# A change to a kernel

A Trainium2 kernel in raw Bass. Each change is traced through the code before it is run; then its result is given, and at the end why.

## The inputs

From the reference program:

~~~python
kernel_name = 'mk_gnn_resnorm_d4_gnn_r8_d2a9d0'
~~~

The reference program's inputs, by name, type and shape:

~~~text
x: float32 [512, 512]
src: int32 [16384]
dst: int32 [16384]
edge_weight: float32 [16384]
L0_gnn_Wqkv: float32 [1536, 512]
L0_gnn_bqkv: float32 [1536]
L0_gnn_Wo: float32 [512, 512]
L0_gnn_bo: float32 [512]
L0_gnn_W1: float32 [512, 512]
L0_gnn_b1: float32 [512]
L0_gnn_g1: float32 [512]
L0_gnn_beta1: float32 [512]
L0_gnn_g2: float32 [512]
L0_gnn_beta2: float32 [512]
L1_gnn_wc: float32 [512, 512]
L1_gnn_wn: float32 [512, 512]
L1_gnn_bias: float32 [512]
L2_gnn_Wq: float32 [512, 512]
L2_gnn_bq: float32 [512]
L2_gnn_Wk: float32 [512, 512]
L2_gnn_bk: float32 [512]
L2_gnn_Wv: float32 [512, 512]
L2_gnn_bv: float32 [512]
L2_gnn_Wo: float32 [512, 512]
L2_gnn_bo: float32 [512]
L2_gnn_W1: float32 [512, 1024]
L2_gnn_b1: float32 [1024]
L2_gnn_W2: float32 [1024, 512]
L2_gnn_b2: float32 [512]
L2_gnn_g1: float32 [512]
L2_gnn_be1: float32 [512]
L2_gnn_g2: float32 [512]
L2_gnn_be2: float32 [512]
L3_gnn_W: float32 [512, 1024]
L3_gnn_b: float32 [512]
~~~

## The kernel

This version passes the check below. Parts that the changes do not touch are left out, as marked.

~~~python
import concourse.bass as bass
from concourse import mybir
from contextlib import ExitStack
FP32 = mybir.dt.float32
BF16 = mybir.dt.bfloat16
FP16 = mybir.dt.float16
I32 = mybir.dt.int32
ALU = mybir.AluOpType
ACT = mybir.ActivationFunctionType
AX = mybir.AxisListType
P = 128
N = 512
D = 512
NB = N // P
H = 8
HD = D // H
E_ = 16384
NT = E_ // P
NG = NT // 2
WIN = 32
NWIN = N // WIN
GI = 4
NI = NG // GI
CH = 2 * GI
CODE = 18
ROWS = CODE + 3
BIT = 16.0
PAIRS = NG // 2
EARLY = 3 * NI // 4
NEG = -1000000000.0
EPS = 1e-05
SCALE = HD ** -0.5
R = 4
NU = 2 * NB
UN = N // 2
STAT_SLOTS = 4
UNIT_HEADS = [0, 2, 1, 3, 4, 6, 5, 7]
def beside_scatter():
    return [[("S", 2 * (c // NB), c % NB), ("S", 2 * (c // NB) + 1, c % NB)] for c in range(NI)]
def ring_order():
    order = []
    def add(stage, index, engine):
        order.append(((stage,) + tuple(index), engine))
    for b in range(NB):
        add("QT", (b,), "A")
    for b in range(NB):
        add("KT", (b,), "A")
    for b in range(NB):
        add("V", (b,), "A")
    for names in beside_scatter():
        for name in names:
            add(name[0], name[1:], "A")
# ... lines 53 to 107 left out
ORDER = ring_order()
POS = {name: k for k, (name, _) in enumerate(ORDER)}
EMPTIED = {}
# ... lines 111 to 114 left out
def gnn_program(nc, a, out):
    ctx = ExitStack()
    with ctx:
        def sb(name, shape, dt=FP32):
            return ctx.enter_context(nc.sbuf_tensor(name, shape, dt))
        def sem(name):
            return ctx.enter_context(nc.semaphore(name))
        X = sb("X", [P, NB, D])
        HH = sb("HH", [P, NB, D])
        RB = sb("RB", [P, NB, D])
        QB = sb("QB", [P, NB, N])
        KB = sb("KB", [P, NB, N])
        VB = sb("VB", [P, NB, D])
        WA = sb("WA", [P, 4, NB, D])
        XT = WA[:, 3, :, :]
        WB = sb("WB", [P, NB, D])
        WC = sb("WC", [P, NB, D])
        A_SD = sb("A_SD", [P, NB, N])
        W_SD = sb("W_SD", [P, NB, N])
        G = sb("G", [P, E_])
        probs = G[:, :].rearrange("p (k n) -> p k n", n=N)
        wqk2 = G[:, 0:4096].rearrange("p (w k n) -> p w k n", w=2, k=NB)
        wcn = G[:, 8192:12288].rearrange("p (w k n) -> p w k n", w=2, k=NB)
        w22 = G[:, 12288:16384].rearrange("p (k n) -> p k n", k=2 * NB)
        sT = G[:, 0:8192].rearrange("p (s h n) -> p s h n", s=4, h=H)
        top = G[:, 8192:8448]
        sum_tree = G[:, 9216:11264].rearrange("p (s h n) -> p s h n", s=2, h=4)
        share = G[:, 11264:11520]
        NADJ = HH
        FT = WA[:, 1:3, :, :].rearrange("p w f n -> p (w f) n")
        w3 = G[:, 0:4096].rearrange("p (w k n) -> p w k n", w=2, k=NB)
        A_DS = WA[:, 0, :, :]
        B_DS = WA[:, 1, :, :]
        probsT = [XT, WA[:, 2, :, :]]
        vec = sb("vec", [P, 9, D])
        col = sb("col", [P, 6, NB])
        q0s = sb("q0s", [P, 2, NB])
        ident = sb("ident", [P, P])
        ones_row = sb("ones_row", [1, P])
        eps = sb("eps", [P, 1])
        st = sb("st", [P, STAT_SLOTS, 8])
        mv = sb("mv", [P, STAT_SLOTS, 2])
        sd = sb("sd", [P, STAT_SLOTS, 1])
        rstd = sb("rstd", [P, STAT_SLOTS, 1])
        nmax = sb("nmax", [P, H * NB])
        row_sums = sb("row_sums", [P, H * NB])
        inverse_sums = sb("inverse_sums", [P, H * NB])
        cnt_s = sb("cnt_s", [P, NB])
        cnt_d = sb("cnt_d", [P, NB])
        rc = sb("rc", [P, 2, NB])
        base_row = sb("base_row", [1, NG + 8])
        base_i = sb("base_i", [1, NG], I32)
        packed_i = sb("packed_i", [1, NI], I32)
        window_i = sb("window_i", [1, NWIN], I32)
        wide_i = sb("wide_i", [1, 1], I32)
        row = sb("row", [1, 4 * P])
        hf = HH[:, :, :].rearrange("p b n -> p (b n)")
        src_i = hf[:, 0:128].bitcast(I32)
        dst_i = hf[:, 128:256].bitcast(I32)
# ... lines 174 to 181 left out
        column_key = hf[:, 1472:1536].bitcast(BF16)
        last_weight = hf[:, 1536:1664]
        mm = hf[:, 1664:1666]
        base_bc = hf[:, 1666:1666 + NG]
        lo_i = hf[:, 1730:1858].bitcast(I32)
        hi_i = hf[:, 1858:1986].bitcast(I32)
# ... lines 188 to 198 left out
        def slots(w):
            return w.rearrange("p (s q n j) -> p s q n j", s=2, q=GI, j=2)
# ... lines 201 to 204 left out
        def src_hot_of(c):
            return early_hot[c // 8][:, c % 8, :, :, :] if c < EARLY else src_hot[:, c % 2, :, :, :]
        src_wide = slots(WB[:, :, :].rearrange("p b n -> p (b n)"))
        cnt_g = hf[:, 256:768].rearrange("p (q b n) -> p q b n", q=GI, b=NB)
        bank_all = ctx.enter_context(nc.psum_tensor("banks", [P, 4, 512], FP32))
        bank = [bank_all[:, i, :] for i in range(4)]
        ring_all = ctx.enter_context(nc.psum_tensor("ring", [P, R, 512], FP32))
# ... lines 212 to 215 left out
        def load_sem(name):
            loads[name] = sem("ld_" + name)
            return loads[name]
        ring_full = sem("ring_full")
        act_emptied = sem("act_emptied")
        dve_emptied = sem("dve_emptied")
# ... lines 222 to 230 left out
        dst_hot_ready = sem("dst_hot_ready")
        weight_hot_ready = sem("weight_hot_ready")
        src_wide_ready = sem("src_wide_ready")
        tile_ranges = sem("tile_ranges")
# ... lines 235 to 244 left out
        group_full = sem("group_full")
        count_ready = sem("count_ready")
        bias_cleared = sem("bias_cleared")
        group_folded = sem("group_folded")
        group_added = sem("group_added")
# ... lines 250 to 277 left out
        def wait_emptied(eng, name):
            engine, count = EMPTIED[name]
            eng.wait_ge(act_emptied if engine == "A" else dve_emptied, count)
        def wait_full(eng, name):
            eng.wait_ge(ring_full, POS[name] + 1)
        def bank_of(name):
            return ring[POS[name] % R]
        def src_hot_at(c):
            return (early_ready, c + 1) if c < EARLY else (src_hot_ready, c + 1 - EARLY)
        def blocks(w):
            return w.rearrange("(k p) n -> p k n", p=P)
# ... lines 289 to 297 left out
            def load(name, dst, src):
                sp.dma_start(dst, src).then_inc(loads[name], 16)
            def load_vector(name):
                load(name, vec[:, slot[name], :], a[name].partition_broadcast(P))
# ... lines 302 to 331 left out
                load_vector(v)
            wait_full(sp, ("V2", NB - 1))
            load("w12a", WC[:, :, :], blocks(a["w12"][:, 0:D]))
            sp.wait_ge(out_full, 2 * NB)
            load("w3a", w3[:, 0, :, :], blocks(a["w3"][0:D, :]))
            load("w3b", w3[:, 1, :, :], blocks(a["w3"][D:2 * D, :]))
            for b in range(NB):
                sp.wait_ge(h_ready, 2 * NB + b + 1)
                sp.dma_start(out[b * P:(b + 1) * P, :], HH[:, b, :]).then_inc(out_stored, 16)
            sp.wait_ge(out_stored, 16 * NB)
        @block.gpsimd
        def _(pool):
            steps = [0]
            def link(ins):
                steps[0] += 1
                ins.then_inc(pool_step, 1)
                pool.wait_ge(pool_step, steps[0])
            link(pool.memset(ident[:, :], 0.0))
            pool.affine_select(out=ident[:, :], in_=ident[:, :], compare_op=ALU.not_equal, fill=1.0, base=0,
                               pattern=[[-1, P]], channel_multiplier=1).then_inc(consts, 1)
            pool.memset(code_l.rearrange("p t k -> p (t k)").bitcast(FP32).rearrange("p (t k) -> p t k", k=16)[:, :, 9:16], 0.0)
            link(pool.memset(code_r.rearrange("p t k -> p (t k)").bitcast(FP32).rearrange("p (t k) -> p t k", k=16)[:, :, 9:16],
                             0.0))
            pool.wait_ge(edges_float, 2)
            pool.memset(ones_row[:, :], 1.0).then_inc(consts, 1)
            pool.memset(eps[:, :], EPS).then_inc(consts, 1)
            pool.wait_ge(consts, 1)
            pool.tensor_copy(ident_16[:, :], ident[:, :]).then_inc(consts, 1)
            def column(code, k):
                return code[:, :, k].rearrange("p (g j i) -> p g j i", j=2, i=4)
            pool.memset(code_l[:, :, CODE], 1.0).then_inc(consts, 1)
            pool.memset(code_l[:, :, CODE + 2], 1.0).then_inc(consts, 1)
            pool.memset(code_r[:, :, CODE + 1], 1.0).then_inc(consts, 1)
            pool.memset(code_r[:, :, CODE + 2], -CODE * BIT * BIT).then_inc(consts, 1)
            pool.iota(column(code_l, CODE + 1), pattern=[[0, NT // 8], [-P, 2], [0, 4]], base=0, channel_multiplier=-1,
                      allow_small_or_imprecise_dtypes=True).then_inc(consts, 1)
            pool.iota(column(code_r, CODE), pattern=[[0, NT // 8], [P, 2], [0, 4]], base=0, channel_multiplier=1,
                      allow_small_or_imprecise_dtypes=True).then_inc(consts, 1)
            pool.iota(iota_2[:, :, :], pattern=[[1, P], [0, 2]], base=0, channel_multiplier=0,
                      allow_small_or_imprecise_dtypes=True).then_inc(consts, 1)
            pool.wait_ge(code_ready, 2)
            pool.memset(A_SD[:, :, :], 0.0).then_inc(zeroed, 1)
            link(pool.memset(W_SD[:, :, :], NEG))
            for b in range(NB):
                pool.affine_select(out=W_SD[:, b, :], in_=W_SD[:, b, :], compare_op=ALU.not_equal, fill=0.0,
                                   base=b * P, pattern=[[-1, N]], channel_multiplier=1).then_inc(diag_set, 1)
            pool.iota(window_i[:, :], pattern=[[WIN, NWIN]], base=0, channel_multiplier=0).then_inc(zeroed, 1)
            def add_counts(g, q, base):
                pool.wait_ge(count_ready, g + 1)
                pool.wait_ge(group_added, g + GI)
                win = A_SD[:, :, bass.ds(base, WIN)]
                pool.tensor_tensor(win, win, cnt_g[:, q, :, :], ALU.add).then_inc(group_added, 1)
            pool.wait_ge(base_ready, 1)
            pool.wait_ge(zeroed, 2)
            pool.engine_nop().then_inc(group_added, GI)
            wide = pool.value_load(wide_i[0:1, 0:1], min_val=0, max_val=1)
            with pool.If(wide < 1):
                with pool.Fori(0, NI) as i:
                    for q in range(GI):
                        base = pool.value_load(base_i[0:1, bass.ds(i * GI + q, 1)], min_val=0, max_val=N - WIN)
                        add_counts(i * GI + q, q, base)
            with pool.Else():
                with pool.Fori(0, NWIN) as w:
                    with pool.Fori(0, NI) as i:
                        for q in range(GI):
                            base = pool.value_load(window_i[0:1, bass.ds(w, 1)], min_val=0, max_val=N - WIN)
                            add_counts(w * NG + i * GI + q, q, base)
            pool.engine_nop().then_inc(count_built, 1)
            pool.wait_ge(loads["bv0"], 16)
            for b in range(NB):
                wait_emptied(pool, ("V", b))
                pool.tensor_tensor(VB[:, b, :], VB[:, b, :], vec[:, slot["bv0"], :], ALU.add).then_inc(values_ready, 1)
            def resid(out_, x_, vector):
                pool.tensor_tensor(out_, x_, vec[:, slot[vector], :], ALU.add).then_inc(resid_ready, 1)
# ... lines 406 to 411 left out
            for b in range(NB):
                resid(QB[:, b, :], X[:, b, :], "be20")
            pool.wait_ge(loads["b10"], 16)
            for b in range(NB):
# ... lines 416 to 448 left out
        def _(act):
# ... lines 450 to 453 left out
            def evac(name, dst, bias=None, scale=1.0, func=ACT.Identity, src=None):
                wait_full(act, name)
                src = bank_of(name)[:, :] if src is None else src(bank_of(name))
                if bias is None:
                    ins = act.activation(dst, src, ACT.Copy, scale=scale)
                else:
                    ins = act.activation(dst, src, func, bias=bias, scale=scale)
                ins.then_inc(act_emptied, 1)
            def turned(name, dst, b):
                evac(name, dst[:, :, b * P:(b + 1) * P], src=lambda t: t[:, :].rearrange("p (k n) -> p k n", k=NB))
            n_std = [0]
            def std():
                act.wait_ge(stats_ready, n_std[0] + 1)
                k = n_std[0] % STAT_SLOTS
                act.activation(sd[:, k, :], mv[:, k, 1:2], ACT.Sqrt, bias=eps[:, :]).then_inc(std_ready, 1)
                n_std[0] += 1
            def norms_ahead(b, n):
                for _ in range(n if b + 1 < NB else 0):
                    std()
            for r in range(4):
                act.wait_ge(codes_turned, 2 * r + 2)
                act.activation(rows_r[:, r * 1024:(r + 1) * 1024], turned_codes[1], ACT.Copy).then_inc(rows_r_ready, 1)
            for b in range(NB):
                evac(("QT", b), QB[:, b, :], bias=q0s[:, 0, b:b + 1], scale=SCALE)
            for b in range(NB):
                evac(("KT", b), KB[:, b, :], bias=col[:, 1, b:b + 1])
            for b in range(NB):
                evac(("V", b), VB[:, b, :])
            def widen(slot_, hot_, ready, lap):
                act.wait_ge(*ready)
                if lap is not None:
                    act.wait_ge(group_full, lap)
                act.activation(src_wide[:, slot_, :, :, :], hot_,
                               ACT.Copy).then_inc(src_wide_ready, 1)
            def take_beside(name):
                k = name[1] * NB + name[2]
                act.wait_ge(pair_full, PAIRS)
                evac(name, probs[:, k, :])
            def take_counts(g, q):
                act.wait_ge(group_full, g + 1)
                act.wait_ge(group_added, g + 1)
                act.activation(cnt_g[:, q, :, :], group_bank[q][:, 0, :, :], ACT.Copy).then_inc(count_ready, 1)
            act.wait_ge(base_ready, 1)
            wide = act.value_load(wide_i[0:1, 0:1], min_val=0, max_val=1)
            with act.If(wide < 1):
                widen(0, src_hot_of(0), src_hot_at(0), None)
                for c in range(NI):
                    for q in range(GI):
                        take_counts(c * GI + q, q)
                        if q == 1 and c + 1 < NI:
                            widen((c + 1) % 2, src_hot_of(c + 1), src_hot_at(c + 1), c * GI or None)
                        if 1 <= q <= 2:
                            take_beside(beside_scatter()[c][q - 1])
            with act.Else():
                for c in range(NI):
                    for name in beside_scatter()[c]:
                        take_beside(name)
                with act.Fori(0, NWIN) as w:
                    with act.Fori(0, NI) as i:
                        widen(0, src_hot[:, 0, :, :, :], (src_hot_ready, w * NI + (i + 1)), None)
                        for q in range(GI):
                            take_counts(w * NG + i * GI + q, q)
            for b in range(NB):
                evac(("AD", b), A_DS[:, b, :])
            def exp0(h, b):
                k = h * NB + b
                act.wait_ge(row_max, k + 1)
                act.activation(probs[:, k, :], probs[:, k, :], ACT.Exp, bias=nmax[:, k:k + 1], scale=-1.0,
                               accum_out=row_sums[:, k:k + 1]).then_inc(exp_done, 1)
            for b in range(NB):
                exp0(0, b)
            for h in range(H):
                for b in range(NB):
                    if h + 1 < H:
                        exp0(h + 1, b)
                    if b % 2 == 0:
                        if b == 0 and h >= 2:
                            act.wait_ge(head_done, h - 1)
                        turned(("PT", h, b), probsT[h % 2], b)
# ... lines 533 to 541 left out
            for b in range(NB + 1):
                if b:
                    evac(("BETA", b - 1), KB[:, b - 1, :])
                if b < NB:
                    turned(("X1T", b), XT, b)
# ... lines 547 to 554 left out
            for b in range(NB):
                evac(("KT2", b), KB[:, b, :], bias=col[:, 3, b:b + 1])
            for b in range(NB):
                evac(("QT2", b), QB[:, b, :], bias=q0s[:, 1, b:b + 1], scale=SCALE)
            def exp2(u):
                wait_emptied(act, ("ST", u, H // 2 - 1))
                act.activation(sT[:, u % 4, :, :], sT[:, u % 4, :, :], ACT.Exp).then_inc(soft_exp, 1)
            act.preload_act_table_set("natural_log_exp_and_others")
            def invert(u):
                act.wait_ge(soft_sum, u + 1)
                act.activation(sum_tree[:, u % 2, 3, :], sum_tree[:, u % 2, 0, :], ACT.Ln).then_inc(log_ready, 1)
                act.wait_ge(log_ready, u + 1)
                act.activation(sum_tree[:, u % 2, 3, :], sum_tree[:, u % 2, 3, :], ACT.Exp,
                               scale=-1.0).then_inc(inverse_ready, 1)
            def take_out(half):
                n = slice(half * UN, (half + 1) * UN)
                for i in range(2):
                    act.wait_ge(out_full, NB + 2 * half + i + 1)
                    act.activation(XT[:, 2 * i:2 * i + 2, n], bank[2 * half + i].rearrange("p (j n) -> p j n", n=UN),
                                   ACT.Copy).then_inc(out_taken, 1)
            def rectified(f, half, src):
                act.activation(FT[:, f, half * UN:(half + 1) * UN], src, ACT.Relu,
                               bias=col[:, 4 + f // NB, f % NB:f % NB + 1]).then_inc(
                                   act_emptied if half else side_evacuated, 1)
            for u in range(NU):
                if u == NU - 1:
# ... lines 581 to 612 left out
        def _(dve):
            steps = [0]
            def link(ins):
                steps[0] += 1
                ins.then_inc(dve_step, 1)
                dve.wait_ge(dve_step, steps[0])
# ... lines 619 to 626 left out
            link(dve.tensor_copy(tr[:, 0:3, 0:NT], bank[2][:, 0:3 * P].rearrange("p (k t) -> p k t", k=3)))
            dve.engine_nop().then_inc(src_turned, 1)
            link(dve.scalar_tensor_tensor(out=window_key, in0=dstT, scalar=float(N), in1=srcT, op0=ALU.mult,
                                          op1=ALU.add))
# ... lines 631 to 646 left out
            def hot(out_, keys):
                return dve.tensor_tensor(out_, iota_2[:, :, :].rearrange("p (q n) j -> p q n j", q=1).broadcast_to(
                    [P, GI, P, 2]), keys.rearrange("p (q n j) -> p q n j", n=1, j=2).broadcast_to([P, GI, P, 2]),
                    ALU.is_equal)
            def chunk(w, c):
                return w[:, c * CH:(c + 1) * CH]
            def early_hots(c):
                hot(src_hot_of(c), chunk(lo_key, c)).then_inc(early_ready, 1)
            def take_codes(r):
                dve.wait_ge(codes_turned, 2 * r + 1)
                dve.tensor_copy(rows_l[:, r * 1024:(r + 1) * 1024], turned_codes[0]).then_inc(rows_l_ready, 1)
            dve.wait_ge(ranges_turned, 1)
            link(dve.tensor_copy(row[:, 0:2 * P], bank[3][0:1, 0:2 * P]))
            link(dve.tensor_tensor(row[:, 2 * P:2 * P + NG], row[:, 0:P:2], row[:, 1:P:2], ALU.min))
            link(dve.tensor_tensor(row[:, 3 * P:3 * P + NG], row[:, P:2 * P:2], row[:, P + 1:2 * P:2], ALU.max))
            take_codes(0)
            link(dve.tensor_scalar(base_row[:, 0:NG], row[:, 2 * P:2 * P + NG], float(N - WIN), None, ALU.min))
            link(dve.tensor_copy(base_i[:, :], base_row[:, 0:NG]))
            link(dve.tensor_scalar(base_i[:, :], base_i[:, :], 2, None, ALU.logical_shift_right))
            quarter = base_i[:, :].rearrange("p (i q) -> p i q", q=GI)
# ... lines 667 to 672 left out
            link(dve.tensor_scalar(base_i[:, :], base_i[:, :], 2, None, ALU.logical_shift_left))
            link(dve.tensor_copy(base_row[:, 0:NG], base_i[:, :]))
            link(dve.tensor_tensor(row[:, 3 * P:3 * P + NG], row[:, 3 * P:3 * P + NG], base_row[:, 0:NG],
                                   ALU.subtract))
            link(dve.tensor_reduce(base_row[:, NG:NG + 1], row[:, 3 * P:3 * P + NG], AX.X, ALU.max))
            dve.tensor_scalar(wide_i[:, :], base_row[:, NG:NG + 1], float(WIN - 1), None,
                              ALU.is_gt).then_inc(base_ready, 1)
            take_codes(3)
            dve.wait_ge(base_spread, 1)
            link(dve.tensor_copy(base_bc, bank[3][:, 2 * P:2 * P + NG]))
            link(dve.tensor_tensor(dst_rel.rearrange("p (g j) -> p g j", j=2), dstT.rearrange("p (g j) -> p g j", j=2),
                                   base_bc.rearrange("p (g j) -> p g j", j=1).broadcast_to([P, NG, 2]), ALU.subtract))
            dve.engine_nop().then_inc(dst_relative, 1)
            link(dve.tensor_tensor(column_key, dst_rel, hiT, ALU.add))
            def src_hots(slot_, keys):
                hot(src_hot[:, slot_, :, :, :], keys).then_inc(src_hot_ready, 1)
            def dst_hots(slot_, keys):
                hot(dst_hot[:, slot_, :, :, :], keys).then_inc(dst_hot_ready, 1)
            def weight_hots(slot_, weights, count):
                dve.wait_ge(dst_hot_ready, count)
                dve.tensor_tensor(weight_hot[:, slot_, :, :, :], dst_hot[:, slot_, :, :, :],
                                  weights.rearrange("p (q n j) -> p q n j", n=1, j=2).broadcast_to([P, GI, P, 2]),
                                  ALU.mult).then_inc(weight_hot_ready, 1)
            for c in range(2):
                early_hots(c)
                dst_hots(c, chunk(column_key, c))
            later_of = later.rearrange("p (i g) c -> p i g c", i=4)
            for p in range(PAIRS):
                dve.wait_ge(pair_full, p + 1)
                dve.tensor_reduce(later_of[:, 2 * (p % 2):2 * (p % 2) + 2, p // 2, :],
                                  bank_all[:, p % 2 * 2:p % 2 * 2 + 2, 0:3 * P].rearrange("p r (c e) -> p r c e", e=P),
                                  AX.X, ALU.max).then_inc(pair_taken, 1)
                if p % 2 and 2 <= p // 2 < EARLY:
                    early_hots(p // 2)
            dve.wait_ge(pair_taken, PAIRS)
            def of_tile(w, j):
                return w.rearrange("p (g j) -> p g j", j=2)[:, :, j]
            link(dve.tensor_tensor(later_even, later[:, :, 0], later[:, :, 1], ALU.max))
            link(dve.scalar_tensor_tensor(out=of_tile(last_weight, 0), in0=later_even, scalar=0.0, in1=of_tile(ewT, 0),
                                          op0=ALU.is_le, op1=ALU.mult))
            link(dve.scalar_tensor_tensor(out=of_tile(last_weight, 1), in0=later[:, :, 2], scalar=0.0,
                                          in1=of_tile(ewT, 1), op0=ALU.is_le, op1=ALU.mult))
            dve.wait_ge(diag_set, NB)
            dve.wait_ge(zeroed, 2)
            dve.engine_nop().then_inc(group_folded, GI)
            def window_start(word, q):
                return dve.snap((((word >> (7 * q)) & 127) * 4).with_bounds(min_val=0, max_val=N - WIN))
            def clear(g, q, base):
                win = W_SD[:, :, bass.ds(base, WIN)]
                dve.wait_ge(count_ready, g + 1)
                dve.wait_ge(group_folded, g + GI)
                dve.scalar_tensor_tensor(out=win, in0=group_bank[q][:, 0, :, :], scalar=0.0, in1=win,
                                         op0=ALU.is_equal, op1=ALU.mult).then_inc(bias_cleared, 1)
                return win
            def fold(g, q, win):
                dve.wait_ge(bias_cleared, g + 1)
                dve.tensor_tensor(win, win, group_bank[q][:, 1, :, :], ALU.add).then_inc(group_folded, 1)
            wide = dve.value_load(wide_i[0:1, 0:1], min_val=0, max_val=1)
            with dve.If(wide < 1):
                for c in range(2):
                    weight_hots(c, chunk(last_weight, c), c + 1)
                def word_of(c):
                    return dve.value_load(packed_i[0:1, c:c + 1], min_val=0, max_val=(1 << 28) - 1)
                word = word_of(0)
                base = window_start(word, 0)
                for c in range(NI):
                    g, more = c * GI, c + 2 < NI
                    for q in range(GI):
                        win = clear(g + q, q, base)
                        if q == GI - 1 and c + 1 < NI:
                            word = word_of(c + 1)
                        if q < GI - 1 or c + 1 < NI:
                            base = window_start(word, (q + 1) % GI)
                        if more and q == GI - 2:
                            dve.wait_ge(group_full, g + GI)
                            if c + 2 >= EARLY:
                                src_hots(c % 2, chunk(lo_key, c + 2))
                        if more and q == GI - 1:
                            weight_hots(c % 2, chunk(last_weight, c + 2), c + 3)
                        fold(g + q, q, win)
                        if more and q == GI - 2:
                            dst_hots(c % 2, chunk(column_key, c + 2))
            with dve.Else():
                dve.tensor_copy(dst_rel, dstT).then_inc(rebuild_step, 1)
                with dve.Fori(0, NWIN) as w:
                    dve.wait_ge(rebuild_step, w * 6 + 1)
                    dve.tensor_scalar(in_window, dst_rel, 0.0, None, ALU.is_ge).then_inc(rebuild_step, 1)
                    dve.wait_ge(rebuild_step, w * 6 + 2)
                    dve.scalar_tensor_tensor(out=in_window, in0=dst_rel, scalar=float(WIN), in1=in_window,
                                             op0=ALU.is_lt, op1=ALU.mult).then_inc(rebuild_step, 1)
                    dve.scalar_tensor_tensor(out=window_key, in0=hiT, scalar=1.0, in1=dst_rel, op0=ALU.add,
                                             op1=ALU.add).then_inc(rebuild_step, 1)
# ... lines 765 to 767 left out
                    dve.tensor_scalar(column_key, window_key, 1.0, None, ALU.subtract).then_inc(rebuild_step, 1)
                    with dve.Fori(0, NI) as i:
                        def chunk_of(keys):
                            return keys[:, bass.ds(i * CH, CH)]
                        src_hots(0, chunk_of(lo_key))
                        dve.wait_ge(rebuild_step, w * 6 + 6)
                        dst_hots(0, chunk_of(column_key))
                        weight_hots(0, chunk_of(last_weight), w * NI + (i + 3))
                        for q in range(GI):
                            g = w * NG + i * GI + q
                            fold(g, q, clear(g, q, w * WIN))
                    dve.tensor_scalar(dst_rel, dst_rel, float(WIN), None, ALU.subtract).then_inc(rebuild_step, 1)
            dve.engine_nop().then_inc(bias_built, 1)
            for b in range(NB):
                wait_full(dve, ("BD", b))
                dve.tensor_copy(B_DS[:, b, :], bank_of(("BD", b))[:, :]).then_inc(dve_emptied, 1)
            dve.wait_ge(dve_emptied, EMPTIED[("BD", NB - 1)][1])
            def row_least(h, b):
                k = h * NB + b
                dve.tensor_tensor_reduce(out=probs[:, k, :], in0=probs[:, k, :], in1=B_DS[:, b, :],
                                         scale=-1.0, scalar=3.0e38, op0=ALU.add, op1=ALU.min,
                                         accum_out=nmax[:, k:k + 1]).then_inc(row_max, 1)
# ... lines 790 to 792 left out
            for h in range(H):
                for b in range(NB):
                    if h + 1 < H:
                        row_least(h + 1, b)
                    if b % 2:
                        if b == 1 and h >= 2:
                            dve.wait_ge(head_done, h - 1)
                        wait_full(dve, ("PT", h, b))
# ... lines 801 to 815 left out
            for b in range(NB):
                dve.wait_ge(out_full, b + 1)
                dve.tensor_tensor(HH[:, b, :].rearrange("p (h d) -> p h d", h=H),
                                  bank[b][:, :].rearrange("p (h d) -> p h d", h=H),
                                  by_row[:, b, :].rearrange("p (h d) -> p h d", d=1).broadcast_to([P, H, HD]),
                                  ALU.mult).then_inc(out_taken, 1)
            n_stats = [0]
            def step(ins):
                steps[0] += 1
                ins.then_inc(dve_step, 1)
                return steps[0]
            def spread_of(z):
                k = n_stats[0] % STAT_SLOTS
                n_stats[0] += 1
                return step(dve.bn_stats(st[:, k, 0:6], z)), k
            def moments(spread):
                done, k = spread
                dve.wait_ge(dve_step, done)
                dve.bn_aggr(mv[:, k, :], st[:, k, 0:6]).then_inc(stats_ready, 1)
                return n_stats[0], k
            def inverse_std(taken):
                n, k = taken
                dve.wait_ge(std_ready, n)
                return step(dve.reciprocal(rstd[:, k, :], sd[:, k, :])), k
            def centered(z, gain, k):
                return step(dve.scalar_tensor_tensor(out=z, in0=z, scalar=mv[:, k, 0:1], in1=vec[:, slot[gain], :],
                                                     op0=ALU.subtract, op1=ALU.mult))
            def scaled(dst, z, shift, inverse, centered_at):
                dve.wait_ge(dve_step, max(inverse[0], centered_at))
                return dve.scalar_tensor_tensor(out=dst, in0=z, scalar=rstd[:, inverse[1], :], in1=shift,
                                                op0=ALU.mult, op1=ALU.add)
            def normed(dst, z, inverse):
                dve.wait_ge(dve_step, inverse[0])
                k = inverse[1]
                return dve.tensor_scalar(dst, z, mv[:, k, 0:1], rstd[:, k, :], ALU.subtract, ALU.mult)
            def take(name, dst, resid):
                wait_full(dve, name)
                dve.tensor_tensor(dst, bank_of(name)[:, :], resid, ALU.add).then_inc(dve_emptied, 1)
            def take_scaled(name, dst, scale, resid):
                wait_full(dve, name)
                dve.scalar_tensor_tensor(out=dst, in0=bank_of(name)[:, :], scalar=scale, in1=resid, op0=ALU.mult,
                                         op1=ALU.add).then_inc(dve_emptied, 1)
            def take_side(b):
                dve.wait_ge(side_full, b + 1)
                dve.tensor_tensor(HH[:, b, :], bank[b], RB[:, b, :], ALU.add).then_inc(side_taken, 1)
# ... lines 861 to 935 left out
            def edges_of(u):
                return A_DS[:, u % NB, u // NB * UN:(u // NB + 1) * UN]
            def center(u):
                wait_full(dve, ("ST", u, H // 2 - 1))
                link(dve.tensor_reduce(top, ring_all[:, :, :].rearrange("p r (i n) -> p n (r i)", n=UN), AX.X,
                                       ALU.max))
                if 4 <= u < NU - 1:
                    dve.wait_ge(head_done, H - 1 + u - 3)
                if u == NU - 1:
                    dve.wait_ge(out_full, NB + 2)
                dve.tensor_tensor(sT[:, u % 4, :, :], ring_all[:, :, :].rearrange("p r (i n) -> p (r i) n", n=UN),
                                  top.rearrange("p (h n) -> p h n", h=1).broadcast_to([P, H, UN]),
                                  ALU.subtract).then_inc(dve_emptied, H // 2)
                wait_emptied(dve, ("ST", u, H // 2 - 1))
            def weigh(u):
                e = sT[:, u % 4, :, :]
                dve.wait_ge(inverse_ready, u + 1)
                link(dve.scalar_tensor_tensor(out=share, in0=edges_of(u), scalar=0.0, in1=sum_tree[:, u % 2, 3, :],
                                              op0=ALU.is_gt, op1=ALU.mult))
                dve.tensor_tensor(e, e, share.rearrange("p (h n) -> p h n", h=1).broadcast_to([P, H, UN]),
                                  ALU.mult).then_inc(soft_ready, 1)
                dve.wait_ge(soft_ready, u + 1)
# ... lines 958 to 980 left out
        def _(pe):
            def claim(name):
                k = POS[name]
                if k >= R:
                    wait_emptied(pe, ORDER[k - R][0])
                return bank_of(name)
            def product(name, lhs, rhs_, n_k=NB):
                t = claim(name)
                for k in range(n_k):
                    last = nc.tensor.matmul(t[:, :], lhs(k), rhs_(k), start=(k == 0), stop=(k == n_k - 1))
                last.then_inc(ring_full, 1)
            def turn(name, block_of):
                t = claim(name)
                for k in range(NB):
                    last = nc.tensor.transpose(t[:, k * P:(k + 1) * P], block_of(k), ident[:, :])
                last.then_inc(ring_full, 1)
            def cols(t, k, b):
                return t[:, k, b * P:(b + 1) * P]
# ... lines 999 to 1001 left out
            for k in range(3):
                last = nc.tensor.transpose(bank[2][:, k * P:(k + 1) * P], nat[:, k, :], ident[:, :])
            last.then_inc(edges_turned, 1)
            pe.wait_ge(tile_ranges, 2)
            for k in range(2):
                last = nc.tensor.matmul(bank[3][0:1, k * P:(k + 1) * P], mm[:, k:k + 1], ident[:, :], start=True,
                                        stop=True)
            last.then_inc(ranges_turned, 1)
            def turn_codes():
                pe.wait_ge(code_ready, 2)
                pe.wait_ge(consts, 10)
                for r in range(4):
                    for i, (code, taken) in enumerate(((code_l, rows_l_ready), (code_r, rows_r_ready))):
                        if r:
                            pe.wait_ge(taken, r)
                        by_tile = code.rearrange("p (t i) k -> p t (i k)", i=4)
                        for t in range(8):
                            last = nc.tensor.transpose(turned_codes[i][:, t * P:(t + 1) * P], by_tile[:, r * 8 + t, :],
                                                       ident_16[:, :])
                        last.then_inc(codes_turned, 1)
            pe.wait_ge(consts, 2)
            for k in range(NB):
# ... lines 1024 to 1027 left out
                for b in range(NB):
                    t = claim(("QT", b))
                    last = nc.tensor.matmul(t[:, :], cols(WA[:, 0, :, :], k, b), XT[:, k, :], start=(k == 0),
                                            stop=(k == NB - 1))
                    if k == NB - 1:
                        last.then_inc(ring_full, 1)
            pe.wait_ge(base_ready, 1)
            nc.tensor.matmul(bank[3][:, 2 * P:2 * P + NG], ones_row[:, :], base_row[:, 0:NG], start=True,
                             stop=True).then_inc(base_spread, 1)
            pe.wait_ge(loads["wk0"], 16)
            pe.wait_ge(rows_l_ready, 4)
            pe.wait_ge(rows_r_ready, 4)
            pe.wait_ge(src_turned, 1)
            def compare(p):
                if p == 1:
                    pe.wait_ge(dst_relative, 1)
                if p >= 2:
                    pe.wait_ge(pair_taken, p - 1)
                e = p // 2 * 2 * P
                for i in range(2):
                    part = slice((p % 2 * 2 + i) * 32, (p % 2 * 2 + i + 1) * 32)
                    nc.tensor.matmul(bank[p % 2 * 2 + i][:, 0:2 * P], rows_l[part, e:e + P], rows_r[part, e:e + 2 * P],
                                     start=True, stop=True)
                for i in range(2):
                    part = slice((p % 2 * 2 + i) * 32, (p % 2 * 2 + i + 1) * 32)
                    last = nc.tensor.matmul(bank[p % 2 * 2 + i][:, 2 * P:3 * P], rows_l[part, e + P:e + 2 * P],
                                            rows_r[part, e + P:e + 2 * P], start=True, stop=True)
                last.then_inc(pair_full, 1)
            for b in range(NB):
                t = claim(("KT", b))
                for k in range(NB):
                    last = nc.tensor.matmul(t[:, :], cols(WA[:, 1, :, :], k, b), XT[:, k, :], start=(k == 0),
                                            stop=(k == NB - 1))
                    if k == NB - 1:
                        last.then_inc(ring_full, 1)
                    compare(b * NB + k)
            pe.wait_ge(loads["wv0"], 16)
            for b in range(NB):
                t = claim(("V", b))
                for k in range(NB):
                    last = nc.tensor.matmul(t[:, :], cols(XT, k, b), WA[:, 2, k, :], start=(k == 0), stop=(k == NB - 1))
                    if k == NB - 1:
                        last.then_inc(ring_full, 1)
                    compare((NB + b) * NB + k)
            wait_emptied(pe, ("KT", NB - 1))
            def beside(name):
                h, b = name[1:]
                r = slice((h % 2) * HD, (h % 2 + 1) * HD)
                nc.tensor.matmul(claim(name)[:, :], QB[r, h // 2, b * P:(b + 1) * P], KB[r, h // 2, :],
                                 start=True, stop=True).then_inc(ring_full, 1)
            def hots(count):
                pe.wait_ge(src_wide_ready, count)
                pe.wait_ge(weight_hot_ready, count)
            def group(g, q, slot_, hot_):
                pe.wait_ge(group_folded, g + 1)
                counts, weights = bank[q][:, 0:P], bank[q][:, P:2 * P]
                for j in range(2):
                    nc.tensor.matmul(counts, hot_[:, q, :, j], dst_hot[:, slot_, q, :, j], start=(j == 0),
                                     stop=(j == 1), skip_group_check=True)
                for j in range(2):
                    last = nc.tensor.matmul(weights, src_wide[:, slot_, q, :, j], weight_hot[:, slot_, q, :, j],
                                            start=False, stop=(j == 1), skip_group_check=True)
                last.then_inc(group_full, 1)
            wide = pe.value_load(wide_i[0:1, 0:1], min_val=0, max_val=1)
            with pe.If(wide < 1):
                for c in range(NI):
                    pe.wait_ge(*src_hot_at(c))
                    pe.wait_ge(dst_hot_ready, c + 1)
                    hots(c + 1)
                    for q in range(GI):
                        group(c * GI + q, q, c % 2, src_hot_of(c))
                        if 1 <= q <= 2:
                            beside(beside_scatter()[c][q - 1])
            with pe.Else():
                for c in range(NI):
                    for name in beside_scatter()[c]:
                        beside(name)
                with pe.Fori(0, NWIN) as w:
                    with pe.Fori(0, NI) as i:
                        pe.wait_ge(src_hot_ready, w * NI + (i + 1))
                        pe.wait_ge(dst_hot_ready, w * NI + (i + 3))
                        hots(w * NI + (i + 1))
                        for q in range(GI):
                            group(w * NG + i * GI + q, q, 0, src_hot[:, 0, :, :, :])
            pe.wait_ge(bias_built, 1)
            for b in range(NB):
                turn(("BD", b), lambda k: cols(W_SD, k, b))
            pe.wait_ge(count_built, 1)
            for b in range(NB):
                turn(("AD", b), lambda k: cols(A_SD, k, b))
            pe.wait_ge(values_ready, NB)
            for h in range(H + 1):
                if h < H:
                    for b in range(NB):
                        pe.wait_ge(exp_done, h * NB + b + 1)
                        turn(("PT", h, b), lambda k: cols(probs, h * NB + b, k))
                if h == 0:
                    continue
                g = h - 1
                wait_emptied(pe, ("PT", g, NB - 2))
                wait_emptied(pe, ("PT", g, NB - 1))
                for b in range(NB):
                    for m in range(NB):
                        last = nc.tensor.matmul(bank[b][:, g * HD:(g + 1) * HD],
                                                probsT[g % 2][:, m, b * P:(b + 1) * P],
                                                VB[:, m, g * HD:(g + 1) * HD], start=(m == 0), stop=(m == NB - 1))
                    if g == H - 1:
                        last.then_inc(out_full, 1)
# ... lines 1136 to 1163 left out
            for b in range(NB):
                product(("SUM", b), lambda k: cols(A_DS, k, b), lambda k: KB[:, k, :])
            pe.wait_ge(loads["wqk2"], 32)
            pe.wait_ge(loads["wv2"], 16)
# ... lines 1168 to 1178 left out
            def out_of(j, half):
                return bank[2 * half + j // 2][:, j % 2 * UN:(j % 2 + 1) * UN]
            def others_out(u):
                m, half = u % NB, u // NB
                wait_emptied(pe, ("V2", m))
                pe.wait_ge(notadj_ready, m + 1)
                for j in range(H // 2):
                    nc.tensor.matmul(out_of(j, half), cols(VB, m, j), NADJ[:, m, half * UN:(half + 1) * UN],
                                     start=(m == 0 and j % 2 == 0), stop=False, skip_group_check=True)
            def heads_out(u):
                m, half = u % NB, u // NB
                pe.wait_ge(soft_ready, u + 1)
                for h in range(H):
                    last = nc.tensor.matmul(out_of(h // 2, half)[h % 2 * HD:(h % 2 + 1) * HD, :],
                                            VB[:, m, h * HD:(h + 1) * HD], sT[:, u % 4, UNIT_HEADS.index(h), :],
                                            start=False, stop=(m == NB - 1), skip_group_check=True)
                    if m == NB - 1 and h % 4 == 3:
                        last.then_inc(out_full, 1)
                if m < NB - 1:
                    last.then_inc(head_done, 1)
            def scores(u):
                m, n = u % NB, slice(u // NB * UN, (u // NB + 1) * UN)
                for p in range(0, H // 2, 2):
                    pair = [claim(("ST", u, p)), claim(("ST", u, p + 1))]
                    for i in range(2):
                        for j, t in enumerate(pair):
                            h = UNIT_HEADS[2 * (p + j) + i]
                            r = slice((h % 2) * HD, (h % 2 + 1) * HD)
                            last = nc.tensor.matmul(t[:, i * UN:(i + 1) * UN], KB[r, h // 2, m * P:(m + 1) * P],
                                                    QB[r, h // 2, n], start=True, stop=True)
                            if i == 1:
                                last.then_inc(ring_full, 1)
            def side_product(b):
                if b == 0:
                    pe.wait_ge(out_taken, NB + 2)
                for k in range(NB):
                    last = nc.tensor.matmul(bank[b], cols(XT, k, b), WB[:, k, :], start=(k == 0), stop=(k == NB - 1))
                last.then_inc(side_full, 1)
            def hidden(f, half, t):
                w1 = WC if f < NB else W_SD
                for k in range(NB):
                    last = nc.tensor.matmul(t, cols(w1, k, f % NB), XT[:, k, half * UN:(half + 1) * UN], start=(k == 0),
                                            stop=(k == NB - 1))
                last.then_inc(ring_full if half else side_full, 1)
            wait_emptied(pe, ("KT2", NB - 1))
            wait_emptied(pe, ("QT2", NB - 1))
# ... lines 1225 to 1276 left out
def kernel(x, src, dst, edge_weight, L0_gnn_Wqkv, L0_gnn_bqkv, L0_gnn_Wo, L0_gnn_bo, L0_gnn_W1, L0_gnn_b1,
# ... lines 1278 to 1283 left out
    def turned(w):
        return np.ascontiguousarray(np.asarray(w).T)
# ... lines 1286 to 1300 left out
    aps = {k[3:]: nc.dram_tensor(k, v.shape, mybir.dt.from_np(v.dtype), kind="ExternalInput").ap()
           for k, v in arrays.items()}
    out = nc.dram_tensor("out_x", (N, D), FP32, kind="ExternalOutput").ap()
# ... lines 1304 to 1307 left out
~~~

## The check

Each version is built for the chip and then run in the instruction-level simulator with its race detector on. The run must end, and the outputs must be finite and agree with the reference within bounds. A version can fail by a data race, a semaphore race, a deadlock, NaN or inf, wrong values, a read of memory that it has not written, or a refusal by the build. The simulator fills memory that was never written with NaN and refuses most reads of bytes that still belong to an earlier tile.

## Change 1, to the kernel above

~~~diff
--- before.py
+++ after.py
@@ -27,6 +27,7 @@
 BIT = 16.0
 PAIRS = NG // 2
 EARLY = 3 * NI // 4
+AHEAD = 3
 NEG = -1000000000.0
 EPS = 1e-05
 SCALE = HD ** -0.5
@@ -152,6 +153,8 @@
         ident = sb("ident", [P, P])
         ones_row = sb("ones_row", [1, P])
         eps = sb("eps", [P, 1])
+        zero_row = sb("zero_row", [1, N], BF16)
+        touched = sb("touched", [1, NG], BF16)
         st = sb("st", [P, STAT_SLOTS, 8])
         mv = sb("mv", [P, STAT_SLOTS, 2])
         sd = sb("sd", [P, STAT_SLOTS, 1])
@@ -347,6 +350,7 @@
                 ins.then_inc(pool_step, 1)
                 pool.wait_ge(pool_step, steps[0])
             link(pool.memset(ident[:, :], 0.0))
+            link(pool.memset(zero_row[:, :], 0.0))
             pool.affine_select(out=ident[:, :], in_=ident[:, :], compare_op=ALU.not_equal, fill=1.0, base=0,
                                pattern=[[-1, P]], channel_multiplier=1).then_inc(consts, 1)
             pool.memset(code_l.rearrange("p t k -> p (t k)").bitcast(FP32).rearrange("p (t k) -> p t k", k=16)[:, :, 9:16], 0.0)
@@ -377,7 +381,7 @@
                                    base=b * P, pattern=[[-1, N]], channel_multiplier=1).then_inc(diag_set, 1)
             pool.iota(window_i[:, :], pattern=[[WIN, NWIN]], base=0, channel_multiplier=0).then_inc(zeroed, 1)
             def add_counts(g, q, base):
-                pool.wait_ge(count_ready, g + 1)
+                pool.wait_ge(count_ready, g + GI + 1)
                 pool.wait_ge(group_added, g + GI)
                 win = A_SD[:, :, bass.ds(base, WIN)]
                 pool.tensor_tensor(win, win, cnt_g[:, q, :, :], ALU.add).then_inc(group_added, 1)
@@ -493,6 +497,9 @@
                 act.wait_ge(group_full, g + 1)
                 act.wait_ge(group_added, g + 1)
                 act.activation(cnt_g[:, q, :, :], group_bank[q][:, 0, :, :], ACT.Copy).then_inc(count_ready, 1)
+            for c in range(AHEAD):
+                for name in beside_scatter()[c]:
+                    take_beside(name)
             act.wait_ge(base_ready, 1)
             wide = act.value_load(wide_i[0:1, 0:1], min_val=0, max_val=1)
             with act.If(wide < 1):
@@ -502,11 +509,11 @@
                         take_counts(c * GI + q, q)
                         if q == 1 and c + 1 < NI:
                             widen((c + 1) % 2, src_hot_of(c + 1), src_hot_at(c + 1), c * GI or None)
-                        if 1 <= q <= 2:
-                            take_beside(beside_scatter()[c][q - 1])
+                        if 1 <= q <= 2 and c + AHEAD < NI:
+                            take_beside(beside_scatter()[c + AHEAD][q - 1])
             with act.Else():
                 for c in range(NI):
-                    for name in beside_scatter()[c]:
+                    for name in beside_scatter()[c + AHEAD] if c + AHEAD < NI else ():
                         take_beside(name)
                 with act.Fori(0, NWIN) as w:
                     with act.Fori(0, NI) as i:
@@ -715,11 +722,12 @@
             dve.wait_ge(diag_set, NB)
             dve.wait_ge(zeroed, 2)
             dve.engine_nop().then_inc(group_folded, GI)
+            dve.engine_nop().then_inc(count_ready, GI)
             def window_start(word, q):
                 return dve.snap((((word >> (7 * q)) & 127) * 4).with_bounds(min_val=0, max_val=N - WIN))
             def clear(g, q, base):
                 win = W_SD[:, :, bass.ds(base, WIN)]
-                dve.wait_ge(count_ready, g + 1)
+                dve.wait_ge(group_full, g + 1)
                 dve.wait_ge(group_folded, g + GI)
                 dve.scalar_tensor_tensor(out=win, in0=group_bank[q][:, 0, :, :], scalar=0.0, in1=win,
                                          op0=ALU.is_equal, op1=ALU.mult).then_inc(bias_cleared, 1)
@@ -727,10 +735,10 @@
             def fold(g, q, win):
                 dve.wait_ge(bias_cleared, g + 1)
                 dve.tensor_tensor(win, win, group_bank[q][:, 1, :, :], ALU.add).then_inc(group_folded, 1)
+            for c in range(2):
+                weight_hots(c, chunk(last_weight, c), c + 1)
             wide = dve.value_load(wide_i[0:1, 0:1], min_val=0, max_val=1)
             with dve.If(wide < 1):
-                for c in range(2):
-                    weight_hots(c, chunk(last_weight, c), c + 1)
                 def word_of(c):
                     return dve.value_load(packed_i[0:1, c:c + 1], min_val=0, max_val=(1 << 28) - 1)
                 word = word_of(0)
@@ -743,6 +751,7 @@
                             word = word_of(c + 1)
                         if q < GI - 1 or c + 1 < NI:
                             base = window_start(word, (q + 1) % GI)
+                            dve.tensor_copy(touched[:, g + q:g + q + 1], zero_row[:, bass.ds(base, 1)])
                         if more and q == GI - 2:
                             dve.wait_ge(group_full, g + GI)
                             if c + 2 >= EARLY:
@@ -1070,16 +1079,18 @@
                         last.then_inc(ring_full, 1)
                     compare((NB + b) * NB + k)
             wait_emptied(pe, ("KT", NB - 1))
-            def beside(name):
-                h, b = name[1:]
-                r = slice((h % 2) * HD, (h % 2 + 1) * HD)
-                nc.tensor.matmul(claim(name)[:, :], QB[r, h // 2, b * P:(b + 1) * P], KB[r, h // 2, :],
-                                 start=True, stop=True).then_inc(ring_full, 1)
-            def hots(count):
+            def beside(c):
+                for name in beside_scatter()[c]:
+                    h, b = name[1:]
+                    r = slice((h % 2) * HD, (h % 2 + 1) * HD)
+                    nc.tensor.matmul(claim(name)[:, :], QB[r, h // 2, b * P:(b + 1) * P], KB[r, h // 2, :],
+                                     start=True, stop=True).then_inc(ring_full, 1)
+            def hots(count, weights):
                 pe.wait_ge(src_wide_ready, count)
-                pe.wait_ge(weight_hot_ready, count)
+                pe.wait_ge(weight_hot_ready, weights)
             def group(g, q, slot_, hot_):
                 pe.wait_ge(group_folded, g + 1)
+                pe.wait_ge(count_ready, g + 1)
                 counts, weights = bank[q][:, 0:P], bank[q][:, P:2 * P]
                 for j in range(2):
                     nc.tensor.matmul(counts, hot_[:, q, :, j], dst_hot[:, slot_, q, :, j], start=(j == 0),
@@ -1088,25 +1099,27 @@
                     last = nc.tensor.matmul(weights, src_wide[:, slot_, q, :, j], weight_hot[:, slot_, q, :, j],
                                             start=False, stop=(j == 1), skip_group_check=True)
                 last.then_inc(group_full, 1)
+            for c in range(AHEAD):
+                beside(c)
             wide = pe.value_load(wide_i[0:1, 0:1], min_val=0, max_val=1)
             with pe.If(wide < 1):
                 for c in range(NI):
                     pe.wait_ge(*src_hot_at(c))
                     pe.wait_ge(dst_hot_ready, c + 1)
-                    hots(c + 1)
+                    hots(c + 1, c + 1)
                     for q in range(GI):
                         group(c * GI + q, q, c % 2, src_hot_of(c))
-                        if 1 <= q <= 2:
-                            beside(beside_scatter()[c][q - 1])
+                        if q == 1 and c + AHEAD < NI:
+                            beside(c + AHEAD)
             with pe.Else():
                 for c in range(NI):
-                    for name in beside_scatter()[c]:
-                        beside(name)
+                    if c + AHEAD < NI:
+                        beside(c + AHEAD)
                 with pe.Fori(0, NWIN) as w:
                     with pe.Fori(0, NI) as i:
                         pe.wait_ge(src_hot_ready, w * NI + (i + 1))
                         pe.wait_ge(dst_hot_ready, w * NI + (i + 3))
-                        hots(w * NI + (i + 1))
+                        hots(w * NI + (i + 1), w * NI + (i + 3))
                         for q in range(GI):
                             group(w * NG + i * GI + q, q, 0, src_hot[:, 0, :, :, :])
             pe.wait_ge(bias_built, 1)
~~~

### Trace

1. The hunks in order.
- `AHEAD = 3` is a new constant.
- `zero_row` [1,512] BF16 and `touched` [1,64] BF16 are new, 1024 + 128 bytes per partition.
- Pool gains a linked memset of `zero_row`.
- `add_counts` waits for `count_ready` at g + GI + 1 instead of g + 1.
- ACT takes the score tiles of c = 0..2 before its branch, and those of c + 3 inside it.
- DVE adds GI to `count_ready` by an `engine_nop`. `clear` waits for `group_full` instead of `count_ready`.
- The first two `weight_hots` move before the DVE branch.
- A one-element copy into `touched` follows each `window_start`, except the first.
- PE issues `beside(0..2)` before its branch and `beside(c + AHEAD)` after q = 1. `group` also waits for `count_ready`. `hots` takes two counts.

2. Constants: NT = 128, NG = 64, GI = 4, NI = 16, EARLY = 12, PAIRS = 32. `beside_scatter()[c]` names heads 2*(c//4) and 2*(c//4)+1 at block c%4. Thus c = 0..2 fills probs blocks 0,4, 1,5, 2,6, and c = 15 fills 27 and 31. The index reaches 15 at c = 12, and c = 13..15 add nothing. Every tile is produced and taken once, in the old order, so `POS` still matches.

3. Can the early tiles hang? PE issues six. The first four claims wait for V tiles, which ACT empties before `take_beside`. The fifth and sixth wait for S tiles 0 and 1, which ACT takes after `pair_full` reaches 32. PE issued those pairs before `beside`. In the loop, tile 2(c+3) needs tile 2(c+1) emptied. ACT takes that at trip c-2, or before the branch when c < 2. At c = 0, tiles 6 and 7 need tiles 2 and 3, taken up front. No cycle.

4. `count_ready` now has two incrementing engines. Can a wait be met by the wrong mix? `group(0)` waits for 1. ACT cannot increment until `group_full` is 1, which needs `group(0)`. So the DVE nop's +4 precedes every ACT increment through PE's wait. Pool at g = 0 needs 5, which is nop plus take 0; at g = 63 it needs 68, which is nop plus 64 takes. PE at g = 4 needs 5, so count 0 is out of bank 0. At g = 63 it needs 64, so take 59 is done. No ambiguous threshold.

5. May PE overwrite a bank still being read? For g, `group_folded >= g + 1` proves fold g-4, and the new wait proves ACT's take g-4. At g = 4, q = 0, both readers of bank 0 have finished. At g = 63 they are fold 59 and take 59. The wait lost from `clear` is replaced here.

6. ACT take g and DVE clear g now both start on `group_full >= g + 1`, and both read `group_bank[q][:, 0]`. Nothing orders the two; before, `clear` waited for the take. Fold g may also overlap the take. The bytes are only read, so the simulated values cannot change and no byte hazard exists between them. The Trainium skill's PSUM page counts reads against reads on one bank and quadrant as a collision on silicon. A detector that enforced this would stop at g = 0. The printed lines do not show whether the detector compares two readers. This stays open as the main danger.

7. Does the earlier evacuation overwrite live hots? `early_hot` is declared in omitted lines. Each chunk is GI*P*2 BF16, 2048 bytes, exactly one probs block. As a test only, suppose chunks 0..7 lie in blocks 16..23. At trip 5, q = 1, ACT writes block 16; block 20 follows at q = 2. Those are chunks 0 and 4, both read by PE at or before trip 4, and ACT has passed `group_full` 22. Trip 6 writes chunks 1 and 5, and trip 8 writes 3 and 7. Chunk 8 in block 24 would be written at trip 9. Each is behind its reader, so a lead of three fits that layout. The placement itself is not printed.

8. What else in G might live under blocks 0..6? `take_beside` retains `act.wait_ge(pair_full, PAIRS)`, which follows the last compare reads of `rows_l` and `rows_r`. That guard applies to the early copies as well.

9. `zero_row`: who writes it before DVE reads it? The linked memset completes before Pool goes on. Pool's `zeroed` increments come later and DVE waits for `zeroed` at 2. The base is at most 480 inside 512 columns. The `touched` column is at most 62, since the copy is skipped at c = 15, q = 3. Each column up to 62 is written once and none is read. DVE may read and write BF16 SBUF here.

10. The extra link precedes `affine_select`, so `ident` is still complete first, and `steps` counts both memsets. The 1152 bytes of growth are small; the full total includes omitted tensors.

11. Moved `weight_hots`: slots 0 and 1 wait for `dst_hot_ready` 1 and 2, both from the preceding setup. `last_weight` was produced under `link`. The narrow trips wait for `weight_hot_ready` c + 1; the in-loop call for c + 2 makes that count c + 3, as before. In the wide path two increments already exist, and PE's w*NI + i + 3 starts at 3 to match. `src_wide_ready` correctly keeps i + 1.

12. Middle trip c = 7. ACT `widen(8)` waits for `group_full` 28, so slot 0's trip 6 readers are done. DVE at q = 2 waits for `group_full` 32 before rewriting the hot slots. PE at g = 28 needs `count_ready` 29, which is take 24. Pool's add 24 also needs 29, and ACT's take 28 needs `group_added` 29, which is add 24. Progress holds. At c = 15 no further hot or tile is requested.

13. Wide path. ACT and PE both run the remaining thirteen pairs before their Fori. DVE's nop lies before its branch, so counts agree. `clear` on `group_full` and the paired PE waits hold for w*NG + i*GI + q as above.

14. Weighing: semaphore counts, ring claims, buffer reuse and new operands close. The riskiest access is the concurrent ACT and DVE read of one PSUM bank from step 6. Its bytes are protected against the next write by `pe.wait_ge(count_ready, g + 1)` with the fold wait. If the check treats two readers as a bank conflict, that is the first failure, at group 0. As the values stay right and no write is unordered, a pass is forecast with moderate confidence.

Verdict before the run: it passes the check (chance of passing: 60 in 100).

### Result

The version failed with a data race.

~~~text
PsumBankConflict: PSUM bank conflict (core 0): DVE READ(banks) and the earlier Activation READ(banks) both use PSUM bank 0, partitions 0-31, and nothing orders them: the earlier instruction is Activation instruction #26 and engine DVE is only synchronized with Activation instructions through #25.
Prior Instruction I-560 : ACT Activation wait:S[group_added]>=1 out=[dt.float32@HH_set+256:[[2048, 128], [1, 128]]] in=[dt.float32@banks_set:[[2048, 128], [1, 128]], 0, 1, 0] func=ActivationFunctionType.Copy  update:S[count_ready]++1
Current Instruction I-1567 : DVE TensorScalarPtr out=[dt.float32@W_SD_set:R[DVE_tmp_1565][[2048, 128], [512, 4], [1, 32]]] in=[dt.float32@banks_set:[[2048, 128], [1, 128]], 0, dt.float32@W_SD_set:R[DVE_tmp_1565][[2048, 128], [512, 4], [1, 32]]] op0=AluOpType.is_equal reverse0=False op1=AluOpType.mult reverse1=False apply_transpose=False is_tensor_scalar_addr=False is_scalar_tensor_tensor=True is_tensor_tensor_scan=False negate_second_output=False  update:S[bias_cleared]++1
~~~

## Trying a fix

Step 6 found this: Activation #26, take 0, reads PSUM bank 0 while DVE's clear 0, synchronized only through #25, reads it. Clear, and so fold, must follow the take. Waiting for `count_ready` at g + GI + 1 supplies that, nop included, and serves both branches in one line.

~~~diff
--- before.py
+++ after.py
@@ -728,5 +728,5 @@
             def clear(g, q, base):
                 win = W_SD[:, :, bass.ds(base, WIN)]
-                dve.wait_ge(group_full, g + 1)
+                dve.wait_ge(count_ready, g + GI + 1)
                 dve.wait_ge(group_folded, g + GI)
                 dve.scalar_tensor_tensor(out=win, in0=group_bank[q][:, 0, :, :], scalar=0.0, in1=win,
~~~

Clear 0 waits for 5: four from the nop and one from take 0, which itself waited for PE. Fold follows clear through `bias_cleared`. Take g needs only `group_full`, Pool's add g - 4 and hots requested in earlier trips, so no cycle forms. The remaining risk is a second fault behind this one: the earlier score copies may reach something live in G whose placement is left out. A pass is likelier than not. Chance of passing: 80 in 100.

The patched version passed the check.

The run confirms the added order: with `clear` behind the take, the check passes; a chip was not run. The patch cures the fault and gives up the overlap of `clear` with ACT's take. The shifted counts and the early score tiles stay. From group 4 on, PE's own `count_ready` wait is now implied by take, clear, fold and `group_folded`. The try's "needs only" leaves out the score tiles: ACT's order puts a `take_beside` before the takes at q = 2 and q = 3. PE issues that tile after group q = 1 of the same trip, which waits for no clear of that trip, so there is still no cycle. The run does not show whether the wide branch, which shares `clear`, was taken.

## Why change 1 failed

The rule is that of the Trainium skill's PSUM page: two engines may not access one bank and 32-partition quadrant at once, and two reads count. Before the change, `dve.wait_ge(count_ready, g + 1)` in `clear` protected the pair, because the take itself raises `count_ready`. The hazard is real on the chip when the two reads overlap in time: the page measured ScalarE-read with VectorE-read raising `PSUM_COLLISION` on 20/20 executes, with readers mostly getting wrong data.

The trace in hindsight. Step 6 found the exact pair, group and rule, and left one point open: "The printed lines do not show whether the detector compares two readers." The result shows that the race detector does so. The engines' other waits, ACT's on `group_added` and DVE's on `group_folded`, do not order the pair.

Step 5 is false where it says "The wait lost from `clear` is replaced here." PE's `count_ready` wait protects the next matmul in the bank, not one reader from the other.

Step 13 repeats the error for the wide path, which calls the same `clear` and `take_counts`. Step 14 then weighed "no write is unordered", though the conflict needs no write.

The recounted figures in steps 2, 3, 4, 7 and 12 hold. The trace named no second fault, and the patched version's run showed none.

To carry over. When a change removes or moves a wait between PSUM accesses, look for another order between every two accesses by different engines (TensorE, ScalarE, VectorE) to one bank and quadrant, two reads included. A wait that only protects the next matmul does not order two readers.
